# A change to a kernel

A Trainium2 kernel in Tile for eight cores. Each change is traced through the code before it is run; then its result is given, and at the end why.

## The inputs

From the reference program:

~~~python
kernel_name = 'mk_prb_d1_jaxref_r4_e54384'
_drawn_inputs = setup_float32
def setup_float32(seed: int=0):
    np.random.seed(seed)
    _w = jnp.asarray
    def _L0_attn_setup():
        import jax, jax.numpy as jnp
        import numpy as np
        NUM_HEADS = 16
        ROPE_BASE = 10000.0
        def _rotate_half(x):
            xr = x.reshape(*x.shape[:-1], -1, 2)
            x1, x2 = (xr[..., 0], xr[..., 1])
            return jnp.stack((-x2, x1), axis=-1).reshape(x.shape)
        def _rope(x):
            hd = x.shape[-1]
            n = x.shape[-2]
            inv_freq = 1.0 / ROPE_BASE ** (jnp.arange(0, hd, 2, dtype=jnp.float32) / hd)
            freqs = jnp.outer(jnp.arange(n, dtype=jnp.float32), inv_freq)
            freqs = jnp.repeat(freqs, 2, axis=-1)
            return x * jnp.cos(freqs) + _rotate_half(x) * jnp.sin(freqs)
        key = jax.random.key(0)
        k0, k1, k2 = jax.random.split(key, 3)
        B, N, D = (2, 512, 256)
        X = jax.random.normal(k0, (B, N, D), jnp.float32)
        Wqkv = jax.random.normal(k1, (D, 3 * D), jnp.float32) * D ** (-0.5)
        Wout = jax.random.normal(k2, (D, D), jnp.float32) * D ** (-0.5)
        bout = jnp.zeros((D,), jnp.float32)
        return {'X': X, 'Wqkv': Wqkv, 'Wout': Wout, 'bout': bout}
    _L0_attn_in = _L0_attn_setup()
    def _L0_ffn_setup():
        import jax, jax.numpy as jnp
        import numpy as np
        NUM_TRUE = 8
        NUM_NULL = 2
        NUM_EXPERTS = NUM_TRUE + NUM_NULL
        TOP_K = 2
        key = jax.random.key(0)
        k0, k1, k2 = jax.random.split(key, 3)
        B, S, D = (4, 512, 256)
        inputs = jax.random.normal(k0, (B, S, D), dtype=jnp.float32)
        gate_w = jax.random.normal(k1, (NUM_EXPERTS, D), dtype=jnp.float32) * 0.02
        gate_b = jnp.zeros((NUM_EXPERTS,), dtype=jnp.float32)
        expert_w = jax.random.normal(k2, (NUM_TRUE, D, D), dtype=jnp.float32) * 0.02
        expert_b = jnp.zeros((NUM_TRUE, D), dtype=jnp.float32)
        return {'inputs': inputs, 'gate_w': gate_w, 'gate_b': gate_b, 'expert_w': expert_w, 'expert_b': expert_b}
    _L0_ffn_in = _L0_ffn_setup()
    _d = {'L0_attn_X': _L0_attn_in['X'], 'L0_attn_Wqkv': _L0_attn_in['Wqkv'], 'L0_attn_Wout': _L0_attn_in['Wout'], 'L0_attn_bout': _L0_attn_in['bout'], 'L0_ffn_gate_w': _L0_ffn_in['gate_w'], 'L0_ffn_gate_b': _L0_ffn_in['gate_b'], 'L0_ffn_expert_w': _L0_ffn_in['expert_w'], 'L0_ffn_expert_b': _L0_ffn_in['expert_b']}
    _x0 = _d['L0_attn_X']
    _d['L0_attn_X'] = jax.random.normal(jax.random.fold_in(jax.random.key(0), 1), (2, 2048, 256), dtype=_x0.dtype)
    del _x0
    return _d
def setup_float32(seed=0):
    import zlib
    import numpy as np
    out = dict(_drawn_inputs(seed))
    spreads = {'L0_attn_bout': (0.0, 0.1), 'L0_ffn_gate_b': (0.0, 0.1), 'L0_ffn_expert_b': (0.0, 0.1)}
    factors = {}
    for name, (base, spread) in spreads.items():
        noise = np.random.default_rng([zlib.crc32(name.encode()), seed]).standard_normal(out[name].shape)
        drawn = base * np.exp(spread * noise) if base else spread * noise
        out[name] = jnp.asarray(drawn.astype(out[name].dtype))
    for name, factor in factors.items():
        out[name] = (out[name] * factor).astype(out[name].dtype)
    return out
def setup_inputs():
    return {k: jnp.asarray(v).astype(jnp.bfloat16) for k, v in setup_float32(0).items()}
~~~

## The kernel

This version passes the check below. Parts that the changes do not touch are left out, as marked.

~~~python
import contextlib
import numpy as np
import ml_dtypes
import concourse.bass as bass
import concourse.tile as tile
from concourse import mybir
F32 = mybir.dt.float32
BF16 = mybir.dt.bfloat16
ALU = mybir.AluOpType
ACTF = mybir.ActivationFunctionType
AX = mybir.AxisListType
N = 2048
D = 256
GROUPS = [list(range(8))]
PIECES = [(0, 512), (512, 512), (1024, 512), (1536, 384), (1920, 128)]
HEAT = 1150
BIG = float(np.float32(3.0e38).astype(ml_dtypes.bfloat16))
LIMIT = (4.0 * 60.0) ** 2
SUBS = [(0, 0, 256), (0, 256, 256), (1, 512, 512), (2, 1024, 512), (3, 1536, 384), (4, 1920, 128)]
def input_shard_spec():
    return {"L0_attn_X": ("core_a", None, None)}
def _tables():
# ... lines 23 to 26 left out
    rope = np.tile(half, (4, 1)).astype(ml_dtypes.bfloat16)
    i = np.arange(128)
    ident = np.eye(128, dtype=np.float32)
    tri = np.where(i[None, :] >= i[:, None], BIG, 0.0).astype(np.float32)
# ... lines 31 to 70 left out
def kernel(tc: tile.TileContext, ins: dict, outs: list) -> None:
    nc = tc.nc
    ET = mybir.EngineType
# ... lines 74 to 85 left out
    scratch = nc.dram_tensor("c_scratch", [8, 512], BF16)
    st = contextlib.ExitStack()
    with st:
        const = st.enter_context(tc.tile_pool(name="const", bufs=1))
        work = st.enter_context(tc.tile_pool(name="work", bufs=2))
        ppool = st.enter_context(tc.tile_pool(name="ppool", bufs=5))
        ps_s = st.enter_context(tc.psum_pool(name="ps_s", bufs=1))
        ps_o = st.enter_context(tc.psum_pool(name="ps_o", bufs=1))
        ps_m = st.enter_context(tc.psum_pool(name="ps_m", bufs=2))
        st.enter_context(tc.manual_schedule())
        X = const.tile([128, 16, 256], BF16, name="X")
        xv = x_d[0, :, :].rearrange("(n p) d -> p n d", p=128)
        cst = const.tile([128, 650], BF16, name="cst")
        rope = const.tile([128, N], BF16, name="rope")
        wfull = const.tile([128, 2, 3, 4, 64], BF16, name="wfull")
        warm = const.tile([128, 1], F32, name="warm")
        wsrc = const.tile([128, 512], BF16, name="wsrc")
        VA = const.tile([128, 16, 4, 32], BF16, name="VA")
        woutp = const.tile([128, 4, 256], BF16, name="woutp")
        xo = const.tile([128, 4, 256], BF16, name="xo")
        gw = const.tile([10, 256], BF16, name="gw")
        gb = const.tile([128, 10], BF16, name="gb")
        ebias = const.tile([9, 256], BF16, name="ebias")
        ew = const.tile([128, 8, 2, 256], BF16, name="ew")
# ... lines 110 to 125 left out
        osend = [const.tile([128, 2, 512], BF16, name="osend%d" % c) for c in range(3)]
        for c in range(3):
            nc.vector.memset(osend[c][:], 0.0)
        gs = nc.sync.partition_id() % 4
# ... lines 130 to 141 left out
        ident = cst[:, 0:128]
        fold = cst[:, 128:256]
        tri = cst[:, 256:384]
# ... lines 145 to 148 left out
        wps = ps_o.tile([128, 512], F32, name="OT")
        def dummy(n):
            for _ in range(n):
                nc.tensor.matmul(wps[:], lhsT=wsrc[:, 0:128], rhs=wsrc[:], start=True, stop=True)
        dummy(14)
        wqk = const.tile([128, 2, 8, 2, 8, 2], BF16, name="wqk")
        wv = const.tile([128, 2, 64], BF16, name="wv")
        def wslice(s, g):
            return wfull[:, :, s, bass.ds(g, 1), :].squeeze(2)
        def wprep_act(s, g):
            r = wslice(s, g)
            nc.scalar.copy(out=wqk[:, :, 4 * s:4 * s + 4, 0].rearrange("p k h i t -> p k h (i t)"), in_=r.rearrange("p k (h i) -> p k h i", h=4))
            rt = r.rearrange("p k (h i t) -> p k h i t", h=4, t=2)
            nc.scalar.mul(out=wqk[:, :, 4 * s:4 * s + 4, 1, :, 0], in_=rt[:, :, :, :, 1], mul=-1.0)
            nc.scalar.copy(out=wqk[:, :, 4 * s:4 * s + 4, 1, :, 1], in_=rt[:, :, :, :, 0])
        wqk_f = wqk[:].rearrange("p k a b c d -> p k (a b c d)")
        XT = const.tile([128, 2, N], BF16, name="XT")
        QK = const.tile([128, 2, N], BF16, name="QK")
        KT = const.tile([128, N], BF16, name="KT")
        QT = QK[:, 0, :]
        stats = const.tile([128, 16, 6], F32, name="stats")
        mv = const.tile([128, 16, 2], F32, name="mv")
        rstd = const.tile([128, 16], F32, name="rstd")
        nmr = const.tile([128, 16], F32, name="nmr")
        ve = const.tile([128, 16], F32, name="ve")
        mhalf = const.tile([128, 4], F32, name="mhalf")
        nc.vector.memset(mhalf[:], -0.5)
        def rows(i):
            return X[:, i, :]
        def ln_stats(i0, n):
            for i in range(i0, i0 + n):
                nc.vector.bn_stats(out=stats[:, i, :], in_=rows(i))
            for i in range(i0, i0 + n):
                nc.vector.bn_aggr(out=mv[:, i, :], in_=stats[:, i, :])
        def ln_rstd(i0, n):
            nc.vector.tensor_scalar(out=ve[:, i0:i0 + n], in0=mv[:, i0:i0 + n, 1], scalar1=1e-5, scalar2=None, op0=ALU.add)
            nc.gpsimd.tensor_tensor(out=rstd[:, i0:i0 + n], in0=ve[:, i0:i0 + n], in1=mhalf[:, 0:n], op=ALU.pow)
        def ln_dve(i, dst):
            nc.vector.tensor_scalar(out=dst, in0=rows(i), scalar1=mv[:, i, 0:1], scalar2=rstd[:, i:i + 1], op0=ALU.subtract, op1=ALU.mult)
        def ln_pool(i0, n, dst):
            nc.gpsimd.tensor_tensor(out=nmr[:, i0:i0 + n], in0=mv[:, i0:i0 + n, 0], in1=rstd[:, i0:i0 + n], op=ALU.mult)
            nc.gpsimd.tensor_scalar(out=nmr[:, i0:i0 + n], in0=nmr[:, i0:i0 + n], scalar1=-1.0, scalar2=None, op0=ALU.mult)
            for i in range(i0, i0 + n):
                nc.gpsimd.tensor_scalar(out=dst[:, i - i0, :], in0=rows(i), scalar1=rstd[:, i:i + 1], scalar2=nmr[:, i:i + 1], op0=ALU.mult, op1=ALU.add)
        def transposes(src, n):
            tp = ps_m.tile([128, 2, 128 * n], BF16, name="misc")
            for j in range(n):
                for k in range(2):
                    nc.tensor.transpose(tp[:, k, 128 * j:128 * j + 128], src[:, j, 128 * k:128 * k + 128], ident)
            return tp
        def proj(dst, s, t0, tw):
            for k in range(2):
                nc.tensor.matmul(dst, lhsT=wqk_f[:, k, 128 * s:128 * s + 128], rhs=XT[:, k, t0:t0 + tw], start=(k == 0), stop=(k == 1))
        def vproj(n0, n):
            vp = ps_m.tile([128, n, 64], F32, name="misc")
            for j in range(n):
                for k in range(2):
                    nc.tensor.matmul(vp[:, j, :], lhsT=XT[:, k, 128 * (n0 + j):128 * (n0 + j) + 128], rhs=wv[:, k, :], start=(k == 0), stop=(k == 1))
            return vp
        def vcopy(vp, n0, n):
            nc.vector.tensor_copy(out=VA[:, n0:n0 + n, :, 0:16], in_=vp[:].rearrange("p j (h i) -> p j h i", h=4))
        def ropemul(s, ps, t0, tw):
            nc.vector.tensor_tensor(out=QK[:, s, t0:t0 + tw], in0=ps, in1=rope[:, t0:t0 + tw], op=ALU.mult)
        stats_done = [0]
        def stats_gen(n0, xn):
            ln_stats(n0, 2)
            yield 0.95, 0, 1
            ln_stats(n0 + 2, 2)
            ln_rstd(n0, 4)
            ln_pool(n0, 4, xn)
            stats_done[0] += 1
            yield 1.0, 0, 1
        def chunk_gen(t0, xn):
            n0, tw = t0 // 128, 512
            for hf in range(2):
                tp = transposes(xn[:, 2 * hf:2 * hf + 2, :], 2)
                nc.vector.tensor_copy(out=XT[:, :, t0 + 256 * hf:t0 + 256 * hf + 256], in_=tp[:])
                yield 0.35, 0.25, 1
            pk = ps_m.tile([128, tw], F32, name="misc")
            proj(pk[:], 1, t0, tw)
            ropemul(1, pk[:], t0, tw)
            yield 0.6, 0.5, 1
            pf = ps_m.tile([128, tw], F32, name="misc")
            nc.tensor.matmul(pf[:], lhsT=fold, rhs=QK[:, 1, t0:t0 + tw], start=True, stop=True)
            nc.vector.tensor_copy(out=KT[:, t0:t0 + tw], in_=pf[:])
            yield 0.6, 0.25, 1
            pq = ps_m.tile([128, tw], F32, name="misc")
            proj(pq[:], 0, t0, tw)
            ropemul(0, pq[:], t0, tw)
            yield 0.6, 0.5, 1
            vp = vproj(n0, 4)
            vcopy(vp, n0, 4)
            yield 0.35, 0.3, 1
        every = {pi: const.tile([128, 8, PIECES[pi][1]], BF16, name="every%d" % pi) for pi in (3, 4)}
        orecv = [const.tile([128, 8, 128], BF16, name="orecv%d" % c) for c in range(3)]
        y_all = [const.tile([128, 8, 256], BF16, name="y_all%d" % c) for c in range(3)]
        f_last = const.tile([128, 8, 256], BF16, name="f_last")
        f_mine = const.tile([128, 4, 256], BF16, name="f_mine")
        turn = [0]
        def next_stream():
            turn[0] += 1
            return "s%d" % (turn[0] % 3)
        def gather(dst, src):
            with tc.collective(replica_groups=GROUPS, shared_outs=[dst], sems=1, stream=next_stream()) as cc:
                (recv,) = cc.sems
                cc.remote_dma_broadcast_einops(dst, src, remote_sem=recv, repeat="R p f -> S p R f")
                cc.wait_inc(recv, 16, acquire=[dst])
        def exchange(dst, src):
            with tc.collective(replica_groups=GROUPS, shared_outs=[dst], sems=1, stream=next_stream()) as cc:
                (recv,) = cc.sems
                cc.remote_dma_broadcast_einops(dst, src, remote_sem=recv, rearrange="R p S f -> S p R f")
                cc.wait_inc(recv, 16, acquire=[dst])
        def finish_gen(pi, osb):
            q0, qw = PIECES[pi]
            nt = qw // 128
            lt = ps_m.tile([128, nt, 4], F32, name="misc")
            for j in range(nt):
                nc.tensor.matmul(lt[:, j, :], lhsT=osb[:, 128 * j:128 * j + 128], rhs=sel, start=True, stop=True)
            rl = work.tile([128, 4, 4, 1], F32, name="rl")
            nc.vector.reciprocal(out=rl[:, 0:nt, :, 0], in_=lt[:])
            rx = work.tile([128, 4, 4, 32], BF16, name="rx")
            nc.vector.tensor_copy(out=rx[:, 0:nt], in_=rl[:, 0:nt].to_broadcast([128, nt, 4, 32]))
            yield 0.6, 0.2, 1
            rb = ps_m.tile([128, 512], F32, name="misc")
            for j in range(nt):
                nc.tensor.matmul(rb[:, 128 * j:128 * j + 128], lhsT=rx[:, j].rearrange("p h i -> p (h i)"), rhs=ident, start=True, stop=True)
            if pi < 3:
                nc.vector.tensor_tensor(out=osend[pi][:, bass.ds(bdve, 1), :].squeeze(1), in0=osb[:], in1=rb[:], op=ALU.mult)
                exchange(orecv[pi][:], osend[pi][:].rearrange("p b (g f) -> p (b g) f", g=4))
            else:
                otn = work.tile([128, 512], BF16, name="otn")
                nc.vector.tensor_tensor(out=otn[:, 0:qw], in0=osb[:, 0:qw], in1=rb[:, 0:qw], op=ALU.mult)
                gather(every[pi][:], otn[:, 0:qw])
            yield 0.6, 0.2, 1
        def own_gen(c):
            while not f_done[0]:
                yield 0, 0, 1
            w = ps_m.tile([128, 256], F32, name="misc")
            for r in range(8):
                nc.tensor.matmul(w[:], lhsT=orecv[c][:, r, :], rhs=woutp[:, r % 4, :], start=(r == 0), stop=(r == 7))
            y = work.tile([128, 256], BF16, name="y_own")
            nc.vector.tensor_tensor(out=y[:], in0=w[:], in1=f_mine[:, c, :], op=ALU.add)
            gather(y_all[c][:], y[:])
            for b in range(2):
                nc.sync.dma_start(out=out_d[b, 512 * c:512 * c + 512, :].rearrange("(g p) d -> p g d", p=128), in_=y_all[c][:, 4 * b:4 * b + 4, :])
            yield 0.35, 0.9, 1
        def out_tile(pi, j, y, w):
            q0, qw = PIECES[pi]
            jc = (q0 + 128 * j) // 128 % 4
            for b in range(2):
                for gg in range(4):
                    nc.tensor.matmul(w[:, b, :], lhsT=every[pi][:, 4 * b + gg, 128 * j:128 * j + 128], rhs=woutp[:, gg, :], start=(gg == 0), stop=(gg == 3))
            nc.vector.tensor_tensor(out=y[:, j], in0=w, in1=f_last[:, jc:jc + 5:4, :], op=ALU.add)
            nc.sync.dma_start(out=out_d[:, q0 + 128 * j:q0 + 128 * j + 128, :].rearrange("b p d -> p b d"), in_=y[:, j])
        def out_gen(pi):
            nt = PIECES[pi][1] // 128
            y = work.tile([128, nt, 2, 256], BF16, name="y%d" % nt)
            for j in range(nt):
                w = ps_m.tile([128, 2, 256], F32, name="misc")
                out_tile(pi, j, y, w[:])
                yield 0.6, 0.9, 1
        def ffn_gen():
            while stats_done[0] < 2:
                yield 0, 0, 1
            mvo = const.tile([128, 4, 2], F32, name="mvo")
            rso = const.tile([128, 4], F32, name="rso")
            nc.gpsimd.tensor_copy(out=mvo[:], in_=mv[:].rearrange("p (c g) s -> p c g s", g=4)[:, :, bass.ds(gpool, 1), :].squeeze(2))
            nc.gpsimd.tensor_copy(out=rso[:], in_=rstd[:].rearrange("p (c g) -> p c g", g=4)[:, :, bass.ds(gpool, 1)].squeeze(2))
            xnT = const.tile([128, 2, 512], BF16, name="xnT")
            xrT = const.tile([128, 2, 512], BF16, name="xrT")
# ... lines 319 to 321 left out
            gp = ps_m.tile([128, 2, 10], BF16, name="misc")
            for k in range(2):
                nc.tensor.transpose(gp[:, k, :], gw[:, 128 * k:128 * k + 128], ident[0:10, 0:10])
            gwT = const.tile([128, 2, 10], BF16, name="gwT")
            nc.vector.tensor_copy(out=gwT[:], in_=gp[:])
            yield 0.1, 0.1, 1
            lp = ps_m.tile([128, 5, 10], F32, name="misc")
# ... lines 329 to 333 left out
            lraw = const.tile([128, 5, 10], F32, name="lraw")
            nc.vector.tensor_copy(out=lraw[:], in_=lp[:])
            lg = const.tile([128, 4, 10], F32, name="lg")
            lm = const.tile([128, 4, 10], F32, name="lm")
            top = const.tile([128, 4, 8], F32, name="top")
            rep = const.tile([128, 4, 10], F32, name="rep")
            pool = nc.gpsimd
            pool.tensor_tensor(out=lm[:], in0=lraw[:, 4:5, :].to_broadcast([128, 4, 10]), in1=mvo[:, :, 0:1].to_broadcast([128, 4, 10]), op=ALU.mult)
            pool.tensor_tensor(out=lm[:], in0=lraw[:, 0:4, :], in1=lm[:], op=ALU.subtract)
            pool.tensor_tensor(out=lm[:], in0=lm[:], in1=rso[:].unsqueeze(2).to_broadcast([128, 4, 10]), op=ALU.mult)
            pool.tensor_tensor(out=lg[:], in0=lm[:], in1=gb[:].unsqueeze(1).to_broadcast([128, 4, 10]), op=ALU.add)
            yield 0.1, 0.0, 2
            for j in range(4):
                nc.vector.max(out=top[:, j, :], in_=lg[:, j, :])
            pe = const.tile([128, 4, 10], F32, name="pe")
# ... lines 349 to 354 left out
            nc.scalar.activation(out=pe[:], in_=pe[:], func=ACTF.Exp)
            pool.tensor_tensor(out=pe[:], in0=pe[:], in1=rep[:], op=ALU.mult)
            yield 0.5, 0, 2
            den = const.tile([128, 4, 1], F32, name="den")
            dz = const.tile([128, 4, 1], F32, name="dz")
            nc.vector.reduce_sum(out=den[:], in_=pe[:, :, 0:8], axis=AX.X)
            nc.vector.scalar_tensor_tensor(out=dz[:], in0=den[:], scalar=0.0, in1=den[:], op0=ALU.is_equal, op1=ALU.add)
            nc.vector.reciprocal(out=dz[:], in_=dz[:])
            cw = const.tile([128, 4, 8], BF16, name="cw")
            pool.tensor_tensor(out=cw[:], in0=pe[:, :, 0:8], in1=dz[:].to_broadcast([128, 4, 8]), op=ALU.mult)
            cT = const.tile([9, 512], BF16, name="cT")
            pool.memset(cT[:], 1.0)
            yield 0.5, 0, 2
            cp = ps_m.tile([8, 512], BF16, name="misc")
            for j in range(4):
                nc.tensor.transpose(cp[:, 128 * j:128 * j + 128], cw[:, j, :], ident)
            nc.vector.tensor_copy(out=cT[0:8, :], in_=cp[:])
            nc.sync.dma_start(out=scratch[:, :], in_=cT[0:8, :])
            cb = const.tile([128, 8, 512], BF16, name="cb")
            for e in range(0, 8, 4):
                nc.sync.dma_start(out=cb[:, e:e + 4], in_=scratch[e:e + 4, :].partition_broadcast(128))
            yield 0.35, 0.3, 4
            while not done_chunks[0]:
                yield 0, 0, 1
            for k in range(2):
                nc.sync.dma_start(out=xnT[:, k, :].rearrange("p (c t) -> p c t", c=4), in_=XT[:, k, :].rearrange("p (c g t) -> p c g t", c=4, g=4)[:, :, bass.ds(gs, 1), :].squeeze(2))
            yield 0, 0, 3
            xs = const.tile([128, 8, 2, 512], BF16, name="xs")
            def scale(j, e0, eng):
                t = slice(128 * j, 128 * j + 128)
                eng.tensor_tensor(out=xs[:, e0:e0 + 4, :, t], in0=xnT[:, :, t].unsqueeze(1).to_broadcast([128, 4, 2, 128]), in1=cb[:, e0:e0 + 4, t].unsqueeze(2).to_broadcast([128, 4, 2, 128]), op=ALU.mult)
            scale(2, 4, pool)
            scale(3, 4, pool)
            scale(0, 0, nc.vector)
            yield 0.6, 0, 1
            for j in range(4):
                fp = ps_m.tile([128, 256], F32, name="misc")
                nc.tensor.matmul(fp[:], lhsT=cT[:, 128 * j:128 * j + 128], rhs=ebias[:], start=True, stop=False)
                for e in range(8):
                    for k in range(2):
                        nc.tensor.matmul(fp[:], lhsT=xs[:, e, k, 128 * j:128 * j + 128], rhs=ew[:, e, k, :], start=False, stop=(e == 7 and k == 1))
                    if e == 1 and j < 2:
                        scale(j, 4, nc.vector)
                    if e == 5 and j < 3:
                        scale(j + 1, 0, nc.vector)
                    yield 0.6 * (e == 1 and j < 2 or e == 5 and j < 3), 0.27, 0
                nc.vector.tensor_tensor(out=f_mine[:, j, :], in0=fp[:], in1=xo[:, j, :], op=ALU.add)
                yield 0.35, 0.0, 1
            gather(f_last[:], f_mine[:, 3, :])
            f_done[0] = True
            yield 0, 0, 1
        flag = const.tile([1, 1], mybir.dt.int32, name="flag")
        bound = const.tile([128, 4, 2], F32, name="bound")
        def guard_gen():
            def square(c):
                sq = work.tile([128, 2, 512], BF16, name="sq")
                v = QK[:, 0, 512 * c:512 * c + 512]
                nc.gpsimd.tensor_tensor(out=sq[:, 0], in0=v, in1=v, op=ALU.mult)
                v = KT[:, 512 * c:512 * c + 512]
                nc.gpsimd.tensor_tensor(out=sq[:, 1], in0=v, in1=v, op=ALU.mult)
                return sq
            def largest(c, sq):
                np_ = ps_m.tile([128, 4, 2, 4], F32, name="misc")
                for j in range(4):
                    for t in range(2):
                        nc.tensor.matmul(np_[:, j, t, :], lhsT=sq[:, t, 128 * j:128 * j + 128], rhs=own, start=True, stop=True)
                nc.vector.reduce_max(out=bound[:, c, :], in_=np_[:].rearrange("p j t h -> p t j h"), axis=AX.XY)
            sq0 = square(0)
            sq1 = square(1)
            yield 0, 0, 5
            largest(0, sq0)
            yield 0.2, 0.4, 1
            largest(1, sq1)
            yield 0.2, 0.4, 1
            for c in (2, 3):
                while chunks_done[0] < c - 1:
                    yield 0, 0, 1
                sq = square(c)
                yield 0, 0, 3
                largest(c, sq)
                yield 0.2, 0.4, 1
            bm = const.tile([128, 2], BF16, name="bm")
            nc.vector.reduce_max(out=bm[:], in_=bound[:].rearrange("p c t -> p t c"), axis=AX.X)
            bp = ps_m.tile([1, 2, 128], F32, name="misc")
            for t in range(2):
                nc.tensor.matmul(bp[:, t, :], lhsT=bm[:, t:t + 1], rhs=ident, start=True, stop=True)
            b2 = const.tile([1, 2], F32, name="b2")
            nc.vector.reduce_max(out=b2[:], in_=bp[:], axis=AX.X)
            nc.vector.tensor_scalar(out=flag[:], in0=b2[:, 0:1], scalar1=b2[:, 1:2], scalar2=LIMIT, op0=ALU.mult, op1=ALU.is_gt)
            yield 0.5, 0.1, 2
        def true_max_path(g, osbs):
            lowhot = const.tile([128, 2], F32, name="lowhot")
            nc.vector.tensor_copy(out=lowhot[:], in_=cst[:, 648:650])
            for t0 in range(0, N, 512):
                p = ps_m.tile([128, 512], F32, name="misc")
                nc.tensor.matmul(p[:], lhsT=fold16, rhs=QT[:, t0:t0 + 512], start=True, stop=True)
                nc.vector.tensor_copy(out=QT[:, t0:t0 + 512], in_=p[:])
                v = KT[:, t0:t0 + 512]
                nc.vector.tensor_scalar(out=v, in0=v, scalar1=lowhot[:, 0:1], scalar2=lowhot[:, 1:2], op0=ALU.mult, op1=ALU.add)
            rowmask = const.tile([128, 3968], BF16, name="rowmask")
            colmask = const.tile([128, 1920], BF16, name="colmask")
            tq = ps_m.tile([128, 128], F32, name="misc")
            nc.tensor.matmul(tq[:], lhsT=tri, rhs=ident, start=True, stop=True)
            nc.vector.memset(rowmask[:, 0:1920], 0.0)
            nc.vector.tensor_scalar(out=rowmask[:, 1920:2048], in0=tq[:], scalar1=-BIG, scalar2=None, op0=ALU.add)
            nc.vector.memset(rowmask[:, 2048:3968], -BIG)
            nc.vector.memset(colmask[:, 0:384], -BIG)
            nc.vector.tensor_scalar(out=colmask[:, 384:512], in0=tri, scalar1=-BIG, scalar2=None, op0=ALU.add)
            nc.vector.memset(colmask[:, 512:1920], 0.0)
            mrow = const.tile([128, 4, 32], BF16, name="mrow")
            nc.vector.memset(mrow[:], 0.0)
            sm = const.tile([128, 512], F32, name="sm")
            mx = const.tile([128, 4, 4], F32, name="mx")
            m = const.tile([128, 4], F32, name="m")
            ptmp = const.tile([128, 512], BF16, name="ptmp")
            qi = const.tile([128, 128], BF16, name="qi")
            ki = const.tile([128, 128], BF16, name="ki")
            vi = const.tile([128, 4, 32], BF16, name="vi")
            with tc.For_i(0, 16) as i:
                nc.vector.tensor_copy(out=qi[:], in_=QT[:, bass.ds(i * 128, 128)])
                for h in range(4):
                    r = slice(32 * h, 32 * h + 32)
                    for c in range(4):
                        p = ps_m.tile([128, 512], F32, name="misc")
                        nc.tensor.matmul(p[:], lhsT=qi[r, :], rhs=KT[r, 512 * c:512 * c + 512], start=True, stop=True)
                        nc.vector.tensor_tensor(out=sm[:], in0=p[:], in1=rowmask[:, bass.ds(1920 + 512 * c - i * 128, 512)], op=ALU.add)
                        nc.vector.reduce_max(out=mx[:, h, c:c + 1], in_=sm[:], axis=AX.X)
                nc.vector.reduce_max(out=m[:], in_=mx[:], axis=AX.X)
                nc.vector.tensor_scalar(out=mrow[:, :, 16], in0=m[:], scalar1=-1.0, scalar2=None, op0=ALU.mult)
                p = ps_m.tile([128, 128], F32, name="misc")
                nc.tensor.matmul(p[:], lhsT=mrow[:].rearrange("p h i -> p (h i)"), rhs=ident, start=True, stop=True)
                v = QT[:, bass.ds(i * 128, 128)]
                nc.vector.tensor_tensor(out=v, in0=v, in1=p[:], op=ALU.add)
            OT = ps_o.tile([128, 512], F32, name="OT")
            for pi in osbs:
                q0 = PIECES[pi][0]
                nc.tensor.matmul(OT[:], lhsT=wsrc[:, 0:128], rhs=wsrc[:], start=True, stop=False, skip_group_check=True)
                with tc.For_i(0, q0 // 128 + 4) as kb:
                    nc.vector.tensor_copy(out=ki[:], in_=KT[:, bass.ds(kb * 128, 128)])
                    nc.vector.tensor_copy(out=vi[:], in_=VA[:, bass.ds(kb, 1), :, :].squeeze(1))
                    for h in range(4):
                        r = slice(32 * h, 32 * h + 32)
                        p = ps_m.tile([128, 512], F32, name="misc")
                        nc.tensor.matmul(p[:], lhsT=ki[r, :], rhs=QT[r, q0:q0 + 512], start=True, stop=True)
                        nc.vector.tensor_tensor(out=sm[:], in0=p[:], in1=colmask[:, bass.ds(384 + q0 - kb * 128, 512)], op=ALU.add)
                        nc.scalar.activation(out=ptmp[:], in_=sm[:], func=ACTF.Exp, scale=0.25)
                        nc.tensor.matmul(OT[32 * h:32 * h + 32, :], lhsT=vi[:, h, :], rhs=ptmp[:], start=False, stop=False, tile_position=(0, 32 * h), skip_group_check=True)
                nc.tensor.matmul(OT[:], lhsT=wsrc[:, 0:128], rhs=wsrc[:], start=False, stop=True, skip_group_check=True)
                nc.vector.tensor_copy(out=osbs[pi][:], in_=OT[:])
            def scores(dst, bank):
                for (pi, h, kb, a, w, off) in bank:
                    nc.tensor.matmul(dst[:, off:off + w], lhsT=KT[32 * h:32 * h + 32, 128 * kb:128 * kb + 128], rhs=QT[32 * h:32 * h + 32, a:a + w], start=True, stop=True)
            for gi in sorted({t[1] for t in units[cur["pos"]:] if t[1] < g}):
                banks, width = groups[gi]
                for bi, bank in enumerate(banks):
                    p = ps_m.tile([128, 512], F32, name="misc")
                    scores(p, bank)
                    nc.scalar.activation(out=P_t[gi][:, bi, 0:width], in_=p[:, 0:width], func=ACTF.Exp, scale=0.25)
                mask(gi)
            for bi, bank in enumerate(groups[g][0]):
                scores(S_t[g][:, bi, :], bank)
        groups = _plan()
# ... lines 517 to 535 left out
        def fill(g):
            banks, width = groups[g]
            S = ps_s.tile([128, 3 - g % 2, 512], F32, name="S%d" % (g % 2))
            for si in range(max(len(b) for b in banks)):
                for bi, bank in enumerate(banks):
                    if si >= len(bank):
                        continue
                    (pi, h, kb, a, w, off) = bank[si]
                    nc.tensor.matmul(S[:, bi, off:off + w], lhsT=KT[32 * h:32 * h + 32, 128 * kb:128 * kb + 128], rhs=QT[32 * h:32 * h + 32, a:a + w], start=True, stop=True)
            S_t[g] = S
        def expo(g):
            banks, width = groups[g]
            P = ppool.tile([128, 3 - g % 2, 512], BF16, name="P%d" % (g % 2))
            nb = len(banks)
            nc.scalar.activation(out=P[:, 0:nb, 0:width], in_=S_t.pop(g)[:, 0:nb, 0:width], func=ACTF.Exp, scale=0.25)
            P_t[g] = P
        def mask(g):
            banks, width = groups[g]
            P = P_t[g]
            diag = [[off for (pi, h, kb, a, w, off) in bank if a == 128 * kb] for bank in banks]
            bi, nb, cost = 0, len(banks), 0.0
            while bi < nb:
                e = bi + 1
                while e < nb and diag[e] == diag[bi]:
                    e += 1
                for o in diag[bi]:
                    v = P[:, bi:e, o:o + 128]
                    nc.vector.tensor_tensor(out=v, in0=v, in1=tri.unsqueeze(1).to_broadcast([128, e - bi, 128]), op=ALU.min)
                    cost += 0.06 + 0.07 * (e - bi)
                bi = e
            return cost
        cur = {"pi": 0, "OT": None, "pos": 0}
        def pv(g):
            lanes = [[], [], [], []]
            while cur["pos"] < len(units):
                pi, gi, si, bi, u = units[cur["pos"]]
                if row_end[si_row(u)] > g or pi != cur["pi"]:
# ... lines 573 to 576 left out
            for pi, gi, si, bi, u in batch:
                if cur["OT"] is None:
                    cur["OT"] = ps_o.tile([128, 512], F32, name="OT")
                (_, h, kb, a, w, off) = u
                c0 = a - PIECES[pi][0]
                seen = done.get((pi, h), 0)
                nc.tensor.matmul(cur["OT"][32 * h:32 * h + 32, c0:c0 + w], lhsT=VA[:, kb, h, :], rhs=P_t[gi][:, bi, off:off + w], start=(seen == 0), stop=(seen + 1 == total[pi, h]), tile_position=(0, 32 * h), skip_group_check=True)
                done[pi, h] = seen + 1
                left[pi] -= 1
            pi = cur["pi"]
            if pi < len(PIECES) and left[pi] == 0:
                qw = PIECES[pi][1]
                osb = work.tile([128, 512], BF16, name="osb", bufs=3)
# ... lines 590 to 597 left out
        xnA, xnB, xnC, xnD = [work.tile([128, 2, 256], BF16, name="xn" + c) for c in "ABCD"]
        def norm2(i0, xn):
            for j in range(2):
                ln_dve(i0 + j, xn[:, j, :])
        def xt_act(xn, t0):
            tp = transposes(xn, 2)
            nc.scalar.copy(out=XT[:, :, t0:t0 + 256], in_=tp[:])
# ... lines 605 to 612 left out
        SA = ps_s.tile([128, 3, 512], F32, name="S0")
        SQ = ps_s.tile([128, 2, 512], F32, name="S1")
# ... lines 615 to 620 left out
        dummy(2)
        nc.tensor.matmul(SA[:, 1, 0:256], lhsT=fold, rhs=QK[:, 1, 0:256], start=True, stop=True)
        nc.scalar.copy(out=KT[:, 0:256], in_=SA[:, 1, 0:256])
        KB = ps_m.tile([128, 256], F32, name="misc")
        proj(KB[:], 1, 256, 256)
# ... lines 626 to 631 left out
        FB = ps_m.tile([128, 256], F32, name="misc")
        nc.tensor.matmul(FB[:], lhsT=fold, rhs=QK[:, 1, 256:512], start=True, stop=True)
        nc.scalar.copy(out=KT[:, 256:512], in_=FB[:])
        fill(1)
        expo(1)
# ... lines 637 to 641 left out
        def kq(t0):
            for s_ in (1, 0):
                p = ps_m.tile([128, 256], F32, name="misc")
                proj(p[:], s_, t0, 256)
                ropemul(s_, p[:], t0, 256)
        def fold_act(t0):
            p = ps_m.tile([128, 256], F32, name="misc")
            nc.tensor.matmul(p[:], lhsT=fold, rhs=QK[:, 1, t0:t0 + 256], start=True, stop=True)
            nc.scalar.copy(out=KT[:, t0:t0 + 256], in_=p[:])
        kq(512)
        norm2(6, xnD)
# ... lines 653 to 667 left out
        active = []
        done_chunks, f_done = [False], [False]
        def add(gen, slot, wait=0):
            active.append([gen, slot + wait])
        def zip_gen(a, b):
            for r in a:
                yield r
                yield next(b)
            yield from b
        xn2 = work.tile([128, 4, 256], BF16, name="xn2")
        xn3 = work.tile([128, 4, 256], BF16, name="xn3")
        def seq(a, b):
            yield from a
            yield 0, 0, 2
            yield from b
        c2 = seq(stats_gen(8, xn2), chunk_gen(1024, xn2))
        c3 = chunk_gen(1536, xn3)
        ffn = ffn_gen()
        need = {2: c2, 3: c3}
        add(c2, 4)
        add(stats_gen(12, xn3), 6)
        add(c3, 12)
        guard = guard_gen()
        chunks_done, guard_done, chunk_set = [0], [False], set()
        add(guard, 8)
        add(ffn, 13)
        def finished(gen):
            if gen in (c2, c3):
                chunk_set.add(2 if gen is c2 else 3)
                chunks_done[0] = len(chunk_set)
                done_chunks[0] = len(chunk_set) == 2
            if gen is guard:
                guard_done[0] = True
        def force(gen):
            for _ in gen:
                pass
            active[:] = [a for a in active if a[0] is not gen]
            finished(gen)
        def heat(n):
            w = PIECES[cur["pi"]][1]
            while n > 0:
                m = min(n, w)
                nc.tensor.matmul(cur["OT"][:, 0:m], lhsT=wsrc[:, 0:128], rhs=wsrc[:, 0:m], start=False, stop=False, skip_group_check=True)
                n -= m
        cols_of = [sum(u[4] for bank in banks for u in bank) / 4 for banks, w in groups]
        window = [0.0, 0.0]
        G = len(groups)
        pending, checked = {}, False
        dve = pe_t = last_slot = 0.0
        held = False
        for g in range(4, G + 1):
            if not checked and cur["OT"] is None and guard_done[0]:
                checked = True
                unsafe = nc.values_load(flag[:], min_val=0, max_val=1)
                with tc.If(unsafe > 0):
                    true_max_path(g, pending)
                for pi in pending:
                    add(finish_gen(pi, pending[pi]), g + 1 + pi)
                    add(own_gen(pi), g + 8 + pi)
            if g + 1 < G:
                for c in {u[3] // 512 for bank in groups[g + 1][0] for u in bank}:
# ... lines 729 to 736 left out
            last_slot = slot
            f = None
            before = cur["pos"]
            if g >= G - 4 or g % 2 == 0 or held:
                before = cur["pos"]
                f = pv(g - 2 if g < G - 1 else g - 1)
                pe_t += (0.11 + 0.045 * (cur["pos"] - before)) if cur["pos"] > before else 0.0
                held = f is not None
            if f is not None:
                if not checked:
                    pending[f[0]] = f[1]
                elif f[0] < 3:
                    add(finish_gen(*f), g + 4)
                    add(own_gen(f[0]), g + 12)
                else:
                    active.insert(0, [finish_gen(*f), g + 1])
# ... lines 753 to 755 left out
            for item in list(active):
                while item[1] <= g and dve < slot + 0.2 and pe_t < slot + 0.15:
                    try:
                        d, p, wait = next(item[0])
                        dve += d
                        cols += 1900 * p
                        pe_t += p + 0.11 * (p > 0 and not switched)
                        switched = switched or p > 0
                        item[1] = g + wait
# ... lines 765 to 768 left out
            lack = 3 * HEAT - sum(window) - cols
            if lack > 64 and g < G - 1 and cur["OT"] is not None and all(done.get((cur["pi"], h), 0) for h in range(4)):
                n = min(1024, int(lack / 64) * 64)
                heat(n)
# ... lines 773 to 782 left out
~~~

## The check

Each version is built for the chip and then run in the instruction-level simulator with its race detector on. The run must end, and the outputs must be finite and agree with the reference within bounds. A version can fail by a data race, a semaphore race, a deadlock, NaN or inf, wrong values, a read of memory that it has not written, or a refusal by the build. The simulator fills memory that was never written with NaN and refuses most reads of bytes that still belong to an earlier tile. Tile gives a tile its slot at its first write; tiles of one tag take their slots in the order in which the code first writes them, while other ready work may be reordered; a deadlock over slots is found when the kernel is built.

## Change 1, to the kernel above

~~~diff
--- before.py
+++ after.py
@@ -215,9 +215,12 @@
             yield 0.95, 0, 1
             ln_stats(n0 + 2, 2)
             ln_rstd(n0, 4)
-            ln_pool(n0, 4, xn)
+            ln_pool(n0 + 2, 2, xn[:, 2:4, :])
             stats_done[0] += 1
-            yield 1.0, 0, 1
+            yield 1.0, 0, 2
+            for j in range(2):
+                ln_dve(n0 + j, xn[:, j, :])
+            yield 0.5, 0, 1
         def chunk_gen(t0, xn):
             n0, tw = t0 // 128, 512
             for hf in range(2):
@@ -365,6 +368,10 @@
             cT = const.tile([9, 512], BF16, name="cT")
             pool.memset(cT[:], 1.0)
             yield 0.5, 0, 2
+            while not done_chunks[0]:
+                yield 0, 0, 1
+            for k in range(2):
+                nc.sync.dma_start(out=xnT[:, k, :].rearrange("p (c t) -> p c t", c=4), in_=XT[:, k, :].rearrange("p (c g t) -> p c g t", c=4, g=4)[:, :, bass.ds(gs, 1), :].squeeze(2))
             cp = ps_m.tile([8, 512], BF16, name="misc")
             for j in range(4):
                 nc.tensor.transpose(cp[:, 128 * j:128 * j + 128], cw[:, j, :], ident)
@@ -374,11 +381,6 @@
             for e in range(0, 8, 4):
                 nc.sync.dma_start(out=cb[:, e:e + 4], in_=scratch[e:e + 4, :].partition_broadcast(128))
             yield 0.35, 0.3, 4
-            while not done_chunks[0]:
-                yield 0, 0, 1
-            for k in range(2):
-                nc.sync.dma_start(out=xnT[:, k, :].rearrange("p (c t) -> p c t", c=4), in_=XT[:, k, :].rearrange("p (c g t) -> p c g t", c=4, g=4)[:, :, bass.ds(gs, 1), :].squeeze(2))
-            yield 0, 0, 3
             xs = const.tile([128, 8, 2, 512], BF16, name="xs")
             def scale(j, e0, eng):
                 t = slice(128 * j, 128 * j + 128)
@@ -406,33 +408,19 @@
         flag = const.tile([1, 1], mybir.dt.int32, name="flag")
         bound = const.tile([128, 4, 2], F32, name="bound")
         def guard_gen():
-            def square(c):
+            for c in range(4):
+                while c > 1 and chunks_done[0] < c - 1:
+                    yield 0, 0, 1
                 sq = work.tile([128, 2, 512], BF16, name="sq")
-                v = QK[:, 0, 512 * c:512 * c + 512]
-                nc.gpsimd.tensor_tensor(out=sq[:, 0], in0=v, in1=v, op=ALU.mult)
-                v = KT[:, 512 * c:512 * c + 512]
-                nc.gpsimd.tensor_tensor(out=sq[:, 1], in0=v, in1=v, op=ALU.mult)
-                return sq
-            def largest(c, sq):
+                for t, v in ((0, QK[:, 0, 512 * c:512 * c + 512]), (1, KT[:, 512 * c:512 * c + 512])):
+                    nc.vector.tensor_tensor(out=sq[:, t], in0=v, in1=v, op=ALU.mult)
+                    yield 0.37, 0, 1
                 np_ = ps_m.tile([128, 4, 2, 4], F32, name="misc")
                 for j in range(4):
                     for t in range(2):
                         nc.tensor.matmul(np_[:, j, t, :], lhsT=sq[:, t, 128 * j:128 * j + 128], rhs=own, start=True, stop=True)
                 nc.vector.reduce_max(out=bound[:, c, :], in_=np_[:].rearrange("p j t h -> p t j h"), axis=AX.XY)
-            sq0 = square(0)
-            sq1 = square(1)
-            yield 0, 0, 5
-            largest(0, sq0)
-            yield 0.2, 0.4, 1
-            largest(1, sq1)
-            yield 0.2, 0.4, 1
-            for c in (2, 3):
-                while chunks_done[0] < c - 1:
-                    yield 0, 0, 1
-                sq = square(c)
-                yield 0, 0, 3
-                largest(c, sq)
-                yield 0.2, 0.4, 1
+                yield 0.2, 0.25, 1
             bm = const.tile([128, 2], BF16, name="bm")
             nc.vector.reduce_max(out=bm[:], in_=bound[:].rearrange("p c t -> p t c"), axis=AX.X)
             bp = ps_m.tile([1, 2, 128], F32, name="misc")
@@ -441,6 +429,7 @@
             b2 = const.tile([1, 2], F32, name="b2")
             nc.vector.reduce_max(out=b2[:], in_=bp[:], axis=AX.X)
             nc.vector.tensor_scalar(out=flag[:], in0=b2[:, 0:1], scalar1=b2[:, 1:2], scalar2=LIMIT, op0=ALU.mult, op1=ALU.is_gt)
+            guard_done[0] = True
             yield 0.5, 0.1, 2
         def true_max_path(g, osbs):
             lowhot = const.tile([128, 2], F32, name="lowhot")
@@ -452,7 +441,7 @@
                 v = KT[:, t0:t0 + 512]
                 nc.vector.tensor_scalar(out=v, in0=v, scalar1=lowhot[:, 0:1], scalar2=lowhot[:, 1:2], op0=ALU.mult, op1=ALU.add)
             rowmask = const.tile([128, 3968], BF16, name="rowmask")
-            colmask = const.tile([128, 1920], BF16, name="colmask")
+            colmask = const.tile([128, 2432], BF16, name="colmask")
             tq = ps_m.tile([128, 128], F32, name="misc")
             nc.tensor.matmul(tq[:], lhsT=tri, rhs=ident, start=True, stop=True)
             nc.vector.memset(rowmask[:, 0:1920], 0.0)
@@ -460,7 +449,7 @@
             nc.vector.memset(rowmask[:, 2048:3968], -BIG)
             nc.vector.memset(colmask[:, 0:384], -BIG)
             nc.vector.tensor_scalar(out=colmask[:, 384:512], in0=tri, scalar1=-BIG, scalar2=None, op0=ALU.add)
-            nc.vector.memset(colmask[:, 512:1920], 0.0)
+            nc.vector.memset(colmask[:, 512:2432], 0.0)
             mrow = const.tile([128, 4, 32], BF16, name="mrow")
             nc.vector.memset(mrow[:], 0.0)
             sm = const.tile([128, 512], F32, name="sm")
@@ -678,7 +667,7 @@
         xn3 = work.tile([128, 4, 256], BF16, name="xn3")
         def seq(a, b):
             yield from a
-            yield 0, 0, 2
+            yield 0, 0, 1
             yield from b
         c2 = seq(stats_gen(8, xn2), chunk_gen(1024, xn2))
         c3 = chunk_gen(1536, xn3)
@@ -689,15 +678,13 @@
         add(c3, 12)
         guard = guard_gen()
         chunks_done, guard_done, chunk_set = [0], [False], set()
-        add(guard, 8)
-        add(ffn, 13)
+        add(guard, 14)
+        add(ffn, 10)
         def finished(gen):
             if gen in (c2, c3):
                 chunk_set.add(2 if gen is c2 else 3)
                 chunks_done[0] = len(chunk_set)
                 done_chunks[0] = len(chunk_set) == 2
-            if gen is guard:
-                guard_done[0] = True
         def force(gen):
             for _ in gen:
                 pass
~~~

### Trace

1. Hunks in order:
 - `stats_gen`: `ln_pool` covers only rows 2 and 3 of each chunk. `ln_dve` writes rows 0 and 1 two slots later (tiles `xn2`, `xn3`).
 - `ffn_gen`: the `done_chunks` wait and the two `xnT` DMAs move ahead of `cp`. A `yield 0, 0, 3` goes.
 - `guard_gen`: squares move from Pool to Vector, one chunk at a time (`sq`, `np_`, `bound`). `guard_done[0]` is set inside the generator.
 - `colmask`: 1920 to 2432 columns, and its last memset likewise.
 - `seq`: wait 2 becomes 1. The guard starts at 14 instead of 8, ffn at 10 instead of 13. `finished` loses its guard branch.

2. `ln_pool(n0 + 2, 2, xn[:, 2:4, :])`: for n0=8, i0=10, so `nmr[:, 10:12]` is written, then i=10 goes to `dst[:, 0, :]`, which is xn row 2, and i=11 to row 3. `ln_dve(8, xn[:, 0, :])` and `ln_dve(9, xn[:, 1, :])` fill rows 0 and 1. For n0=12 the same rows of `xn3` are filled. `ln_dve` needs `mv` and `rstd`, and `ln_rstd(n0, 4)` still writes all four. `(x - mean) * rstd` equals `x*rstd + nmr` up to rounding. `nmr` 8 and 9 are unwritten now, and for n0=8 `ln_pool` reads only 10 and 11 of `nmr`. All four rows have a writer.

3. Can a chunk read rows 0 and 1 before they are written? `c2` is `seq(stats_gen, chunk_gen)`, so `yield from a` exhausts the new tail first. `force(c2)` keeps that order too.

4. For `xn3` the two generators are separate: stats at 6, 7, 9 and `c3` at 12. The stats item stands ahead of `c3` in `active`, so `c3` overtakes it only if the second stats step runs at g=11 or later, leaving the third at 13. Printed Vector costs from g=4: 0.95, 1.0, 0.95, then 0.5 + 1.0, a sum of 4.4 through g=7. A slot is about one exponential of 2 or 3 banks. By the Trainium skill's ScalarE page (about 186 ns + 0.833 ns per element) that is 1.04 or 1.47 us, so about 1.25 us on average. The second step lands near g=7 or 8 and the third near 9 or 10, with two or three slots to spare. Masks add tenths. The update of `slot` is left out, so the margin is an estimate. A force of `c3` comes only when chunk 3 queries are needed, far later.

5. `stats_done[0] += 1` precedes the `ln_dve` tail. Is anything counted too early? The reader in ffn takes `mv` and `rstd` only, both issued before the increment. The earlier ffn start is held by `while stats_done[0] < 2`. The left-out parts of `ffn_gen` are not guessed at.

6. `xnT` reads `XT` blocks of all four chunks. The loop on `done_chunks[0]` is still directly ahead of the DMAs, so `XT[:, :, 1024:2048]` has been written in program order, and the Tile dependency makes the sync queue wait. `xnT` is read next in `scale`, after its writes. The `scratch` store and `cb` loads keep their mutual order. The removed yield was a scheduling delay only; no semaphore wait went with it. `cw` and `cT` stay const tiles through the longer wait.

7. Guard: for c=0, slot 14 writes `sq[:, 0]` and slot 15 `sq[:, 1]`; slot 16 runs eight matmuls and the `reduce_max`. Both halves of `sq` are written before the read. Vector inputs are SBUF bf16 starting at partition 0, so the two-input quadrant hazard does not arise. c=1 reads columns 512 to 1023, which prologue calls such as `kq(512)` prepare; part of that prologue is left out. c=2 waits for `chunks_done >= 1`, c=3 for 2. `c2` starts eight slots before `c3` and precedes it in the list, so the first count is chunk 2's. `sq` has two buffers, each consumed before its second successor is written.

8. Does `np_` meet a held PSUM slot? ffn's `fp` spans yields and holds one of two `misc` buffers. The other steps shown take and consume each `misc` tile inside one step. Slots come from a free pool at first write, so the second buffer cycles among them. No cycle forms.

9. `guard_done[0] = True` follows the write of `flag`. `nc.values_load(flag[:])` is traced later and depends on it. The name belongs to the enclosing kernel function and is bound before the generator first runs.

10. The later guard could defer the check. `osb` has bufs=3 and `pending` keeps each osb until `finish_gen`; a fourth pending piece would need a slot whose last reader is written afterwards, a build deadlock. Count: causal blocks per head are 10, 26, 42, 42, 16; times 512 columns over four heads gives 5120, 13312, 21504, 21504, 8192. At about 1280 columns a group the pieces end near groups 4, 14, 31, 48, 54. The guard nominally steps at 14 to 16, 17 to 19, 20 to 22, 23 to 25, and sets its flag at 26. Chunk 3 ends about slot 18 or 19, so c=3 is not held up.

11. Piece 2 finishes its PV near g=33, so the check falls there with pieces 0, 1, 2 pending, three buffers exactly. Slack is about six slots, and the guard precedes ffn in the list, so the 0.27 matmul steps come after it. Vector work up to then is some 25 us against roughly 35 us. `_plan` is left out, so this too is an estimate.

12. `colmask`: for q0=1024, kb=0 the slice is 1408:1920, inside either width. For q0=1536 it would be 1920:2432, now inside. The memset covers 512:2432, so no column is unwritten. Growth is 1024 bytes per partition.

13. Weighing: no printed line gives a certain fault. The riskiest new access is the read of `xn3` rows 0 and 1 by `c3`, closed by list order and the slot 9 against 12 gap. Next is the later check against `osb` bufs=3, closed by about six slots. The forecast is a pass; a slot deadlock or unwritten read is the residual risk.

Verdict before the run: it passes the check (chance of passing: 75 in 100).

### Result

The version deadlocked.

~~~text
concourse.bass_interp.DeadlockException: Deadlock detected!
Tile misc_1111 (needed by I-1108, BassTileConditionalBlock from kernel.py::709) is waiting for a slot of tag 'misc' (without tag= or offset=, a tile's tag is its name) of pool 'ps_m' (bufs=2); only 1 of that tag's slots is held (by misc_1060), but this control-flow block can't start until as many are free as its body uses.
If the tiles on a line above must be live at the same time, raise bufs= for their tag or give some of them another tag.
Core 0, ins I-1380, InstMatmult from kernel.py::533 deadlocked waiting for instruction I-1114, InstTensorScalarPtr from kernel.py::442 to complete in instruction I-1380
Core 0, ins I-1380, InstMatmult from kernel.py::533 deadlocked waiting for instruction I-1227, InstTensorTensor from kernel.py::476 to complete in instruction I-1380
Core 0, ins I-1380, InstMatmult from kernel.py::533 deadlocked waiting for instruction I-1125, InstTensorCopy from kernel.py::440 to complete in instruction I-1380
Core 0, ins I-1380, InstMatmult from kernel.py::533 deadlocked waiting for instruction I-1108, BassTileConditionalBlock from kernel.py::709 to start in instruction I-1380
Core 0, ins I-1381, InstMatmult from kernel.py::533 deadlocked waiting for instruction I-1114, InstTensorScalarPtr from kernel.py::442 to complete in instruction I-1381
Core 0, ins I-1381, InstMatmult from kernel.py::533 deadlocked waiting for instruction I-1227, InstTensorTensor from kernel.py::476 to complete in instruction I-1381
Core 0, ins I-1381, InstMatmult from kernel.py::533 deadlocked waiting for instruction I-1125, InstTensorCopy from kernel.py::440 to complete in instruction I-1381
Core 0, ins I-1381, InstMatmult from kernel.py::533 deadlocked waiting for instruction I-1380, InstMatmult from kernel.py::533 to start in instruction I-1381
Core 0, ins I-1382, InstMatmult from kernel.py::533 de
~~~

## Trying a fix

Step 8 named the tile and missed the block. The message says that the block at line 709, `with tc.If(unsafe > 0)`, needs as many free `misc` slots as its body uses, while misc_1060 holds one of two. Of the printed `misc` tiles only ffn's `fp` outlives its step: eight yields split its accumulation. Its remaining matmuls and the `f_mine` add are written behind the block, and `tc.manual_schedule()` keeps that order here, so the slot cannot come free; line 533, in `fill`, merely waits for the block's `QT` and `KT` writes. The check opens at a piece's end once the guard is done. `add(ffn, 10)`, the dropped yield and `add(guard, 14)` moved ffn against it, so misc_1060 is likely an open `fp`. A repair must close `fp` before the block. Postponing the check to another piece's end would exhaust `osb`; changed start slots would only shift the coincidence.

~~~diff
--- before.py
+++ after.py
@@ -392,4 +392,5 @@
             for j in range(4):
                 fp = ps_m.tile([128, 256], F32, name="misc")
+                fp_open[0] = True
                 nc.tensor.matmul(fp[:], lhsT=cT[:, 128 * j:128 * j + 128], rhs=ebias[:], start=True, stop=False)
                 for e in range(8):
@@ -402,4 +403,5 @@
                     yield 0.6 * (e == 1 and j < 2 or e == 5 and j < 3), 0.27, 0
                 nc.vector.tensor_tensor(out=f_mine[:, j, :], in0=fp[:], in1=xo[:, j, :], op=ALU.add)
+                fp_open[0] = False
                 yield 0.35, 0.0, 1
             gather(f_last[:], f_mine[:, 3, :])
@@ -657,4 +659,5 @@
         active = []
         done_chunks, f_done = [False], [False]
+        fp_open = [False]
         def add(gen, slot, wait=0):
             active.append([gen, slot + wait])
@@ -706,4 +709,8 @@
             if not checked and cur["OT"] is None and guard_done[0]:
                 checked = True
+                while fp_open[0]:
+                    d, p, _ = next(ffn)
+                    dve += d
+                    pe_t += p
                 unsafe = nc.values_load(flag[:], min_val=0, max_val=1)
                 with tc.If(unsafe > 0):
~~~

The loop writes the rest of the open accumulation and its `f_mine` add ahead of the `If`, so every printed `misc` tile has its last reader before the block and both slots can come free. The drained steps read only `xs`, `cT`, `ebias`, `ew` and `xo`, written earlier. ffn cannot end inside the loop. Left are the step 11 estimate on `osb`, the wider `colmask` in a nearly full SBUF, and a second fault behind this one. Chance of passing: 85 in 100.

The patched version passed the check.

The pass confirms that closing `fp` before the `If` is enough; the patched version was not run on a chip. The added loop writes nothing unless `fp_open[0]` is set, so an `fp` was open at the check. The patch cures the fault and keeps the change whole. It gives up spreading the open `fp`'s remaining steps over slots. Reusing one `misc` tile in `true_max_path`, so that the body asks for one slot, is another possible mend; "A repair must close `fp` before the block" was therefore too strict. "The drained steps read only `xs`, `cT`, `ebias`, `ew` and `xo`" is false: they may call `scale`, which reads `xnT` and `cb` and writes `xs`.

## Why change 1 failed

The rule comes from the message: a control-flow block "can't start until as many are free as its body uses". `true_max_path` creates a fresh `misc` tile at every `p = ps_m.tile(...)` and for `tq`, so it asks for both slots of `ps_m`. The passing kernel has the same `misc` tiles in that body and the same `fp` yields. Only timing likely protected it: no `fp` was open when the block was traced.

On a chip. The build stops while the instructions are being ordered, so no program exists and nothing reaches a chip.

The trace in hindsight. Step 8 went wrong: "Slots come from a free pool at first write, so the second buffer cycles among them. No cycle forms." It saw that `fp` "holds one of two `misc` buffers" but tested only the single-step tiles, never the If body, whose repeated `p` tiles make the block ask for both slots. Steps 10 and 11 followed the later check, near g=33, for `osb` alone. Step 11 even placed ffn's "0.27 matmul steps" after the guard, so an `fp` open at the check was in reach.

The change puts the squares on Vector, starts ffn and the guard at other slots, and moves `cp` and the `cb` loads behind the `done_chunks` wait. Together these likely bring the `fp` steps onto the check. The exact slots are estimates. The patched version leaves those lines alone and completes the open `fp` at the check, whichever slot that is.

Step 9 traced only `flag` into the check, not the block's slots. Step 13 repeated the gap: it weighed the later check against `osb` alone and forecast a pass.

To carry over. When a change moves the point where a conditional block is traced, or the work around it, list the tiles held open across generator yields, and check that the slots left free per tag cover all that the block's body uses.
